# A change to a kernel

A Trainium2 kernel in raw Bass. Each change is traced through the code before it is run; then its result is given, and at the end why.

## The inputs

From the reference program:

~~~python
kernel_name = 'mk_gnn_resnorm_d2_gnn_r8_3a8b81'
~~~

The reference program's inputs, by name, type and shape:

~~~text
x: float32 [1250, 512]
src: int32 [21250]
dst: int32 [21250]
edge_attr_20: float32 [21250, 20]
edge_attr_3: float32 [21250, 3]
edge_weight: float32 [21250]
L0_gnn_Ws_self: float32 [3, 512, 512]
L0_gnn_Ws_neigh: float32 [3, 512, 512]
L0_gnn_bs: float32 [3, 512]
L1_gnn_W_in2f_s: float32 [128, 128]
L1_gnn_W_in2f_v: float32 [128, 128]
L1_gnn_Wf1: float32 [20, 128]
L1_gnn_bf1: float32 [128]
L1_gnn_Wf2: float32 [128, 768]
L1_gnn_bf2: float32 [768]
L1_gnn_W1_s: float32 [256, 128]
L1_gnn_W1_v: float32 [256, 128]
L1_gnn_W2_s: float32 [128, 128]
L1_gnn_W2_v: float32 [128, 128]
~~~

## The kernel

This version passes the check below. Parts that the changes do not touch are left out, as marked.

~~~python
from contextlib import ExitStack
import concourse.bass as bass
from concourse import mybir
F32 = mybir.dt.float32
F32R = mybir.dt.float32r
BF16 = mybir.dt.bfloat16
I32 = mybir.dt.int32
I16 = mybir.dt.int16
ALU = mybir.AluOpType
ACT = mybir.ActivationFunctionType
AX = mybir.AxisListType
P = 128
LN_EPS = 1e-5
PI = 3.141592653589793
Y0 = (1.0 / (4.0 * PI)) ** 0.5
Y1 = (3.0 / (4.0 * PI)) ** 0.5
REC = 32
C_ONE, C_CUT, C_DIR, C_DST, C_OWN = 20, 21, 22, 25, 26
NF = C_ONE + 1
M_SCALED, M_SA, M_SB, M_VA, M_ALL = 0, 1, 2, 3, 6
N_SUMS = 8
def plan(n_nodes, n_edges):
    nb = -(-n_nodes // P)
    gt = 4
    gsz = gt * P
    groups = (n_edges + nb * (gsz - 1)) // gsz
    groups += 1 - groups % 2
    ep = max(k for k in range(1, P + 1) if n_edges % k == 0)
    return nb, gt, gsz, groups, ep, n_edges // ep
def over_groups(engine, groups, body):
    body(0, 0)
    body(1, 1)
    with engine.Fori(0, (groups - 5) // 2, 1) as i:
        body(2 * i + 2, 0)
        body(2 * i + 3, 1)
    body(groups - 3, 0)
    body(groups - 2, 1)
    body(groups - 1, 0)
def gnn_resnorm(nc, x, src, dst, edge_f, edge_r, edge_w, ws_self, ws_neigh, bs,
                w_in_s, w_in_v, wf1, bf1, w_f2, bf2, w1_s, w1_v, w2_s, w2_v, out):
    N, D = x.shape
    E = src.shape[0]
    LAYERS = ws_self.shape[0]
    C = w_in_s.shape[0]
    K = D // P
    NB, GT, GSZ, G, EP, ET = plan(N, E)
    T = G * GT
    NP = NB * P
    TAIL = N - (NB - 1) * P
    SH = GSZ.bit_length() - 1
    SLICES = [(s, min(s + 512, NP)) for s in range(0, NP, 512)]
    ST = 5
    assert C == P and D == 4 * P and ET % (2 * ST) == 0 and GSZ == 1 << SH and LAYERS == 3
    slots = nc.dram_tensor("edge_slots", (P * T, REC), F32, kind="Internal").ap()
    table = nc.dram_tensor("node_rows", (NP, D), F32, kind="Internal").ap()
    with ExitStack() as ctx:
        def sb(name, shape, dt=F32):
            return ctx.enter_context(nc.sbuf_tensor(name, shape, dt))
        def sem(name):
            return ctx.enter_context(nc.semaphore(name))
        def at(offset, name, shape, dt=F32):
            return nc.alloc_sbuf_tensor_at(name, shape, dt, offset=offset)
        ps = ctx.enter_context(nc.psum_tensor("ps", [P, 8, 512], F32))
        psf = ps[:, :, :].rearrange("p b n -> p (b n)")
        bias = sb("bias", [P, D])
        WIN = sb("WIN", [P, 2, P])
# ... lines 67 to 99 left out
        R_AT = -(-nc.sbuf_base // 64) * 64
        R_HT = R_AT + 4 * NB * NP
        R_G = R_HT + 8 * K * NP
        R_WS = R_G + 8 * NB * D
        R_WN = R_WS + 8 * K * D
        R_RAW = R_WN + 8 * K * D
        assert R_RAW + 4 * K * D + 4 * ET <= nc.sbuf_usable_end, (R_RAW + 4 * K * D + 4 * ET, nc.sbuf_usable_end)
        AT = at(R_AT, "AT", [P, NB * NP])
        AT_r = at(R_AT, "AT_r", [P, NB, NP], F32R)
        AT_rounded = AT_r[:, :, :].rearrange("p j n -> p (j n)")
        HT = at(R_HT, "HT", [P, 2, K, NP], F32R)
        S0 = at(R_HT + 4 * K * NP, "S0", [P, K, NP])
        GN = at(R_G, "GN", [P, 2, NB, D], F32R)
        Ws = at(R_WS, "Ws", [P, 2, K, D], F32R)
        Wn = at(R_WN, "Wn", [P, 2, K, D], F32R)
        raw = at(R_RAW, "raw", [P, K, D])
# ... lines 116 to 126 left out
        row_i = at(R_RAW + 4 * K * D, "row_i", [EP, ET], I32)[:, :]
        r_raw = ht[:, 0:3 * ET]
        r_sq = ht[:, 3 * ET:6 * ET]
        dst_i = ht[:, 6 * ET:7 * ET].bitcast(I32)
        src_i = ht[:, 7 * ET:8 * ET].bitcast(I32)
        w_raw = ht[:, 8 * ET:9 * ET]
        blk_i = ht[:, 9 * ET:10 * ET].bitcast(I32)
        blk_f = ht[:, 10 * ET:11 * ET]
        place_f = ht[:, 11 * ET:12 * ET]
        place_i = ht[:, 12 * ET:13 * ET].bitcast(I32)
        place_lo = ht[:, 13 * ET:14 * ET].bitcast(I32)
        place_hi = ht[:, 14 * ET:15 * ET].bitcast(I32)
        norm = ht[:, 15 * ET:18 * ET]
        SHARE = T // 4
        shares = (x_in[:, :, :].rearrange("p u n -> p (u n)")[:, 0:SHARE * REC],
                  tmp[:, :, :, :].rearrange("p a b n -> p (a b n)")[:, 0:SHARE * REC])
        oh_dst = at(R_WN, "oh_dst", [P, 4, NP], BF16)
        oh_own = at(R_WN + 8 * NP, "oh_own", [P, 4, P], BF16)
        DH = 5
        deg_hots = at(R_WN, "deg_hots", [EP, DH, NP], BF16)
        degrees = tmp[0:1, :, :, :].rearrange("p a b d -> p (a b d)")[:, 0:NP]
        NC = 1024
        counts_sb = x_in[:, :, :].rearrange("p u n -> p (u n)")
        X = at(R_WN, "X", [P, NB, D])
        XT = at(R_HT + 4 * K * NP, "XT", [P, K, NP])
        TAB = at(R_AT + 4 * K * NP, "TAB", [P, K, NP])
        NA = N_SUMS * P
        agg = at(R_AT, "agg", [P, NB * NA])
        o = R_AT + 4 * NB * NA
        WF = at(o, "WF", [P, 2, 4, P], F32R)
        W1 = at(o + 4096, "W1", [P, 2, 2, P])
# ... lines 158 to 185 left out
        hot = at(o, "hot", [P, 4, P], F32R)
        o += 16 * P
        dots = x_in[:, :, 0:3 * P].rearrange("p u (i f) -> p u i f", i=3)
        msg = at(R_G + 4 * T * REC, "msg", [P, 4, M_ALL, P])
        assert 4 * T * REC + 16 * M_ALL * P <= 8 * NB * D
        assert o <= R_G
        half_agg = NB * NA // 2
        assert half_agg == K * NP
        agg_t = at(R_HT, "agg_t", [P, 2, 8, P])
        sv = at(R_HT + 8192, "sv", [P, 2, 4, P])
        s_tmp = at(R_HT + 12288, "s_tmp", [P, 2, 3, P])
        s = {name: sem(name) for name in (
            "edges_loaded", "x_loaded_0", "x_loaded_1", "x_loaded_2", "x_loaded_3", "weights_loaded",
            "edge_weights_loaded", "raw_loaded", "bias_loaded", "w_hi", "w_split", "pads_written",
            "consts_made", "zeroed", "sort_step", "counts_ready", "blocks_known", "totals_ready", "edge_copied", "norm_sq",
            "norm_ready", "staged", "scattered_0", "scattered_1", "rec_loaded_0", "rec_loaded_1", "rec_split",
            "one_hots", "tile_summed", "block_added", "counts_copied", "counts_added", "deg_hots", "deg_summed", "deg_copied", "deg_ready", "inv_ready",
            "max_ready", "max_turned", "many_ready", "h_turned", "ht_hi", "ht_done", "g_ready", "g_hi",
            "g_done", "own_ready", "own_copied", "dense_ready", "mean_ready", "dense_step", "h_ready", "z_ready", "x_turned", "xt_copied", "var_ready", "std_ready", "x1_ready", "table_ready", "table_copied",
            "table_written", "prep", "staged_f", "f_turned", "ft_copied", "hid_ready",
            "hid_abs", "hid_exp", "hid_ln", "hid_done", "w_ready", "msg_ready", "dot_step", "dot_begun", "act_turns", "hid_full", "hid_hi", "vb_hi", "vb_lo", "rec_hi",
            "va_ready", "edges_summed", "agg_added", "agg_zeroed", "filter_prep", "idx_copied",
            "turns", "agg_turned", "agg_copied", "s_ready", "s_step", "v_copied", "sv_ready", "o_ready",
            "z_step", "out_ready", "written")}
        gathered = [[sem(f"gathered_{h}_{k}") for k in range(GT)] for h in range(2)]
        block = ctx.enter_context(nc.Block())
        def atleast(eng, semaphore, value):
            if not isinstance(value, int) or value > 0:
                eng.wait_ge(semaphore, value)
        class Chain:
            def __init__(self, eng, semaphore):
                self.eng, self.semaphore, self.n = eng, semaphore, 0
            def __call__(self, instruction):
                instruction.then_inc(self.semaphore, 1)
                self.n += 1
                self.eng.wait_ge(self.semaphore, self.n)
        PREPARED = 11
        SORTED = 24
        HALVES = ET // ST
        @block.sync
        def _(sp):
            sp.dma_start(dst_i, dst.rearrange("(p t) -> p t", p=EP)).then_inc(s["edges_loaded"], 16)
# ... lines 228 to 230 left out
            sp.dma_start(f_raw, edge_f.rearrange("(p t) c -> p (t c)", p=EP)).then_inc(s["edges_loaded"], 16)
            sp.dma_start(raw[:, :, :], ws_neigh[0, :, :].rearrange("(k p) n -> p k n", p=P)).then_inc(s["raw_loaded"], 16)
            def load_x(b, load):
                n = P if b < NB - 1 else TAIL
                sp.dma_start(x_in[0:n, load % 4, :], x[b * P:b * P + n, :]).then_inc(s[f"x_loaded_{load % 4}"], 16)
# ... lines 236 to 240 left out
            for i in range(4):
                sp.dma_start(slot_rows[:, i * n:(i + 1) * n], pads[:, :]).then_inc(s["pads_written"], 16)
            sp.wait_ge(s["zeroed"], 3)
            for buf, w in ((WIN[:, 0, :], w_in_s), (WIN[:, 1, :], w_in_v), *((wf1_raw[q:q + NF - 1, :], wf1) for q in range(0, P, 32)),
                           *((wf1_raw[q + NF - 1:q + NF, :], bf1.rearrange("(a f) -> a f", a=1))
                             for q in range(0, P, 32))):
                sp.dma_start(buf, w).then_inc(s["weights_loaded"], 16)
            sp.dma_start(bias[:, :], bs[0:1, :].to_broadcast([P, D])).then_inc(s["bias_loaded"], 16)
            sp.wait_ge(s["w_split"], 1)
            sp.dma_start(raw[:, :, :], ws_self[0, :, :].rearrange("(k p) n -> p k n", p=P)).then_inc(s["raw_loaded"], 16)
            for b in range(4, NB):
                sp.wait_ge(s["h_turned"], b - 3)
                load_x(b, b)
            sp.wait_ge(s["scattered_0"], 16 * ST * (HALVES // 2))
            sp.wait_ge(s["scattered_1"], 16 * ST * (HALVES // 2))
            sp.wait_ge(s["h_turned"], NB)
            sp.wait_ge(s["deg_ready"], 1)
            for i in range(4):
                if i >= 2:
                    sp.wait_ge(s["rec_split"], 2 * (i - 1))
                sp.dma_start(shares[i % 2], slot_rows[:, i * SHARE * REC:(i + 1) * SHARE * REC]).then_inc(s[f"rec_loaded_{i % 2}"], 16)
            with sp.Fori(0, LAYERS - 1, 1) as i:
                for u, w in ((0, ws_neigh), (1, ws_self)):
                    sp.wait_ge(s["w_split"], 2 * i + 2 + u)
                    sp.dma_start(raw[:, :, :], w[bass.ds(i + 1, 1), :, :].rearrange("a (k p) n -> p (a k) n", p=P)
                                 ).then_inc(s["raw_loaded"], 16)
                sp.wait_ge(s["dense_step"], 2 * NB * i + 2 * NB)
                sp.dma_start(bias[:, :], bs[bass.ds(i + 1, 1), :].to_broadcast([P, D])).then_inc(s["bias_loaded"], 16)
            for b in range(4):
                load_x(b, NB + b)
            for b in range(4, NB):
                sp.wait_ge(s["z_ready"], b - 3)
                load_x(b, NB + b)
            sp.wait_ge(s["dense_ready"], LAYERS * NB)
            for buf, w in ((rec[:, :], slot_rows), (wf2_raw[:, :], w_f2),
                           (W1[:, 0, :, :], w1_s.rearrange("(f u) c -> f u c", u=2)),
# ... lines 277 to 292 left out
        def _(pool):
# ... lines 294 to 303 left out
                               pattern=[[1, P]], channel_multiplier=-1).then_inc(s["consts_made"], 1)
            pool.affine_select(out=sel3[:, :], in_=sel3[:, :], compare_op=ALU.not_equal, fill=1.0, base=0,
                               pattern=[[-1, 3]], channel_multiplier=1).then_inc(s["consts_made"], 1)
            pool.iota(iota_g[:, :, :], pattern=[[1, G], [0, NB]], base=0, channel_multiplier=0,
                      allow_small_or_imprecise_dtypes=True).then_inc(s["consts_made"], 1)
            pool.iota(iota_n[:, :], pattern=[[1, NP]], base=0, channel_multiplier=0).then_inc(s["consts_made"], 1)
            pool.wait_ge(s["pads_written"], 64)
            with pool.Fori(0, HALVES // 2, 1) as i:
                for h in range(2):
                    pool.wait_ge(s["staged"], 4 * i + 2 * h + 2)
                    pool.sem_inc(s["turns"], 1)
                    for k in range(ST):
                        pool.indirect_dma_start(
                            out=slots[:, :], out_offset=bass.IndirectOffsetOnAxis(ap=stage_idx[:, h, k:k + 1], axis=0),
                            in_=stage[:, h, k, :], in_offset=None).then_inc(s[f"scattered_{h}"], 16)
            pool.wait_ge(s["blocks_known"], 1)
            pool.wait_ge(s["many_ready"], 1)
            pool.wait_ge(s["prep"], 1)
            def add_counts(g, h, counts):
                pool.wait_ge(s["counts_copied"], g + 1)
                atleast(pool, s["counts_added"], g)
                pool.sem_inc(s["turns"], 1)
                b = nc.gpsimd.value_load(group_block[0:1, bass.ds(g, 1)], min_val=0, max_val=NB - 1)
                a = counts[:, bass.ds(b * NP, NC)]
                pool.tensor_tensor(a, a.bitcast(F32), counts_sb[:, h * NC:(h + 1) * NC], ALU.add).then_inc(s["counts_added"], 1)
            too_many = nc.gpsimd.value_load(many[0:1, 0:1], min_val=0, max_val=1)
            with pool.If(too_many):
                over_groups(pool, G, lambda g, h: add_counts(g, h, AT))
            with pool.Else():
                over_groups(pool, G, lambda g, h: add_counts(g, h, AT_rounded))
            pool.wait_ge(s["rec_split"], 9)
            def copy_index(g, h):
                atleast(pool, s["msg_ready"], 16 * (g - 1))
                pool.tensor_copy(gather_idx[:, h, :], dst_idx[:, bass.ds(g * GT, GT)]).then_inc(s["idx_copied"], 1)
                pool.wait_ge(s["idx_copied"], g + 1)
                pool.sem_inc(s["turns"], 1)
            def gather(h, k):
                pool.indirect_dma_start(
                    out=rows[:, h, k, :], out_offset=None, in_=table[:, :],
                    in_offset=bass.IndirectOffsetOnAxis(ap=gather_idx[:, h, k:k + 1], axis=0),
                ).then_inc(gathered[h][k], 16)
            def edge_group(g, h):
                left = G - 1 - g if isinstance(g, int) else G
                if left >= 1:
                    copy_index(g + 1, 1 - h)
# ... lines 349 to 361 left out
            def split_features(g):
                pool.tensor_tensor(rec_f[:, :, 2:4, 0:NF],
                                   rec[:, bass.ds(g * GT * REC, GT * REC)].rearrange("p (k u c) -> p k u c", u=1, c=REC)
                                   [:, :, :, 0:NF].to_broadcast([P, GT, 2, NF]),
                                   rec_hi[:, :, :].rearrange("p k (u c) -> p k u c", u=1).bitcast(F32)
                                   .to_broadcast([P, GT, 2, NF]), ALU.subtract).then_inc(s["staged_f"], 1)
            def split_hidden(g, h):
                pool.wait_ge(s["hid_hi"], g + 1)
                pool.tensor_tensor(hid[:, h, 1, :], h_full, hid[:, h, 0, :].bitcast(F32), ALU.subtract
                                   ).then_inc(s["hid_done"], 1)
            pool.wait_ge(s["dense_ready"], LAYERS * NB)
            pool.memset(agg[:, 0:half_agg], 0.0).then_inc(s["agg_zeroed"], 1)
            pool.wait_ge(s["rec_hi"], 1)
            split_features(0)
# ... lines 376 to 385 left out
        def _(act):
# ... lines 387 to 392 left out
            act.wait_ge(s["norm_sq"], 1)
            act.activation(norm[:, 0:ET], norm[:, ET:2 * ET], ACT.Sqrt).then_inc(s["norm_ready"], 1)
            act.preload_act_table_set("natural_log_exp_and_others")
            def w_hi(w, n):
                act.wait_ge(s["raw_loaded"], 16 * (n + 1))
                act.activation(w[:, 0, :, :], raw[:, :, :], ACT.Copy).then_inc(s["w_hi"], 1)
            def ht_hi(b, done):
                act.wait_ge(s["h_turned"], done + 1)
                act.activation(HT[:, 0, :, b * P:(b + 1) * P], ps[:, b % 2, :].rearrange("p (k n) -> p k n", k=K),
                               ACT.Copy).then_inc(s["ht_hi"], 1)
            def g_hi(b, done):
                act.wait_ge(s["g_ready"], done + 1)
                act.activation(GN[:, 0, b, :], ps[:, 2 + b % 2, :], ACT.Copy).then_inc(s["g_hi"], 1)
            w_hi(Wn, 0)
            act.wait_ge(s["sort_step"], SORTED)
            def copy_own(b):
                act.wait_ge(s["own_ready"], b + 1)
                act.activation(S0[:, :, b * P:(b + 1) * P], ps[:, 2 + b % 2, :].rearrange("p (k n) -> p k n", k=K),
                               ACT.Copy).then_inc(s["own_copied"], 1)
# ... lines 412 to 418 left out
            act.wait_ge(s["deg_summed"], ET)
            act.activation(degrees, psf[0:1, 2048:2048 + NP], ACT.Copy).then_inc(s["deg_copied"], 1)
            def copy_counts(g, h):
                act.wait_ge(s["tile_summed"], GT * (g + 1))
                atleast(act, s["counts_added"], g - 1)
                act.activation(counts_sb[:, h * NC:(h + 1) * NC], psf[:, 1536 * h:1536 * h + NC], ACT.Copy
                               ).then_inc(s["counts_copied"], 1)
            act.wait_ge(s["rec_split"], 9)
            over_groups(act, G, copy_counts)
            act.wait_ge(s["tile_summed"], T)
# ... lines 429 to 442 left out
            def stage_features(g):
                atleast(act, s["f_turned"], g)
                atleast(act, s["staged_f"], g)
                act.activation(rec_hi[:, :, :],
                               rec[:, bass.ds(g * GT * REC, GT * REC)].rearrange("p (k c) -> p k c", c=REC)[:, :, 0:NF],
                               ACT.Copy).then_inc(s["rec_hi"], 1)
                act.wait_ge(s["rec_hi"], 2 * g + 1)
                act.activation(rec_f[:, :, 0:2, 0:NF], rec_hi[:, :, :].rearrange("p k (u c) -> p k u c", u=1)
                               .bitcast(F32).to_broadcast([P, GT, 2, NF]), ACT.Copy).then_inc(s["rec_hi"], 1)
            for b in range(NB + 1):
# ... lines 453 to 456 left out
                if b == NB:
                    act.wait_ge(s["edge_weights_loaded"], 16 * 7)
                    act.wait_ge(s["filter_prep"], 7)
                    stage_features(0)
                if b >= 1:
# ... lines 462 to 465 left out
            def copy_features(g):
                act.wait_ge(s["f_turned"], g + 1)
                atleast(act, s["hid_ready"], g)
                act.activation(f_t, ps[:, 0, :], ACT.Copy).then_inc(s["ft_copied"], 1)
            def hid_1(g):
                act.wait_ge(s["hid_ready"], g + 1)
                act.activation(h_abs, ps[:, 1, :].rearrange("p (u f) -> p u f", f=P), ACT.Abs).then_inc(s["hid_abs"], 1)
                act.wait_ge(s["hid_abs"], g + 1)
                act.activation(h_exp.rearrange("p (u f) -> p u f", f=P), h_abs, ACT.Exp, scale=-1.0).then_inc(s["hid_exp"], 1)
            def hid_2(g):
                act.wait_ge(s["hid_exp"], g + 1)
                act.activation(h_ln, h_exp, ACT.Ln, bias=half[:, :], scale=0.5).then_inc(s["hid_ln"], 1)
            def hid_hi(g, h):
                act.wait_ge(s["hid_full"], g + 1)
                atleast(act, s["w_ready"], GT * (g - 1))
                act.activation(hid[:, h, 0, :], h_full, ACT.Copy).then_inc(s["hid_hi"], 1)
            def gathered_all(g, h):
                return 16 * (g // 2 + 1) if isinstance(g, int) else 8 * g + (16 if h == 0 else 8)
            def begin_dot(g, h, k):
                n = g * GT + k
                act.wait_ge(gathered[h][k], gathered_all(g, h))
                act.sem_inc(s["act_turns"], 1)
                act.activation(dots[:, k, 0, :], rows[:, h, k, P:2 * P], ACT.Copy,
                               scale=rec[:, bass.ds(n * REC + C_DIR, 1)]).then_inc(s["dot_begun"], 1)
            def direct(g, h, k):
                n = g * GT + k
                act.wait_ge(s["msg_ready"], 4 * n + 2)
                act.activation(vb_hi[:, k, :, :], vb[:, k, :, :], ACT.Copy).then_inc(s["vb_hi"], 1)
                for i in range(3):
                    act.activation(msg[:, k, M_VA + i, :], msg[:, k, M_SCALED, :], ACT.Copy,
                                   scale=rec[:, bass.ds(n * REC + C_DIR + i, 1)]).then_inc(s["va_ready"], 1)
            def group(g, h):
                left = G - 1 - g if isinstance(g, int) else G
# ... lines 499 to 528 left out
            def copy_agg(b):
                act.wait_ge(s["agg_turned"], b + 1)
                if b >= 2:
                    act.wait_ge(s["s_ready"], b - 1)
                for u in range(2):
                    act.activation(agg_t[:, b % 2, 4 * u:4 * u + 4, :],
                                   ps[:, u, :].rearrange("p (m n) -> p m n", m=4), ACT.Copy).then_inc(s["agg_copied"], 1)
# ... lines 536 to 554 left out
        def _(dve):
            v = nc.vector
            v.memset(pads[:, :], 0.0).then_inc(s["zeroed"], 1)
            dve.wait_ge(s["zeroed"], 1)
            v.memset(pads[:, :].rearrange("p (t c) -> p t c", c=REC)[:, :, C_OWN], -1.0).then_inc(s["zeroed"], 1)
            v.memset(wf1_raw[:, :], 0.0).then_inc(s["zeroed"], 1)
            v.memset(ones[:, :], 1.0).then_inc(s["zeroed"], 1)
# ... lines 562 to 566 left out
            v.memset(er[:, :, C_ONE], 1.0).then_inc(s["zeroed"], 1)
            v.memset(er[:, :, C_OWN + 1:REC], 0.0).then_inc(s["zeroed"], 1)
            step = Chain(dve, s["sort_step"])
            step(v.memset(all_ones, 1.0))
# ... lines 571 to 582 left out
            counts = small[0:EP, 0, :]
            v.tensor_tensor(counts, bucket_end[:, 1:NB + 1], bucket_end[:, 0:NB], ALU.subtract).then_inc(s["counts_ready"], 1)
            r3 = lambda a: a.rearrange("p (t c) -> p t c", c=3)
            step(v.tensor_tensor(r_sq, r_raw, r_raw, ALU.mult))
# ... lines 587 to 607 left out
            step(v.scalar_tensor_tensor(out=row_i, in0=place_lo, scalar=float(T), in1=place_hi,
                                        op0=ALU.mult, op1=ALU.add))
            dve.wait_ge(s["norm_ready"], 1)
            step(v.reciprocal(norm[:, 2 * ET:3 * ET], norm[:, 0:ET]))
            step(v.tensor_tensor(er[:, :, C_DIR:C_DIR + 3], r3(r_raw),
# ... lines 613 to 616 left out
            def w_lo(w, n):
                dve.wait_ge(s["w_hi"], n + 1)
                v.tensor_tensor(w[:, 1, :, :], raw[:, :, :], w[:, 0, :, :].bitcast(F32), ALU.subtract).then_inc(s["w_split"], 1)
            def ht_lo(b, u, done):
                dve.wait_ge(s["ht_hi"], done + 1)
                v.tensor_tensor(HT[:, 1, :, bass.ds(b * P, P)], ps[:, u, :].rearrange("p (k n) -> p k n", k=K),
                                HT[:, 0, :, bass.ds(b * P, P)].bitcast(F32), ALU.subtract).then_inc(s["ht_done"], 1)
            def g_lo(b, u, done):
                dve.wait_ge(s["g_hi"], done + 1)
                v.tensor_tensor(GN[:, 1, bass.ds(b, 1), :], ps[:, 2 + u:3 + u, :],
                                GN[:, 0, bass.ds(b, 1), :].bitcast(F32), ALU.subtract).then_inc(s["g_done"], 1)
            def stage_edges(i, h):
                atleast(dve, s[f"scattered_{h}"], 16 * ST * i)
                v.tensor_copy(stage[:, h, :, :].rearrange("p k c -> p (k c)"),
                              E_rec[:, bass.ds((i * 2 + h) * (ST * REC), ST * REC)]).then_inc(s["staged"], 1)
                v.tensor_copy(stage_idx[:, h, :], row_i[:, bass.ds((i * 2 + h) * ST, ST)]).then_inc(s["staged"], 1)
            stage_edges(0, 0)
            stage_edges(0, 1)
# ... lines 635 to 643 left out
            PER = ET // left // DH * DH
            def degree_hots(t, k):
                atleast(dve, s["deg_summed"], t - DH + 1)
                v.tensor_scalar(deg_hots[:, k % DH, :], iota_n[0:EP, :], E_rec[:, bass.ds(t * REC + C_DST, 1)], None,
                                ALU.is_equal).then_inc(s["deg_hots"], 1)
# ... lines 649 to 658 left out
            for k in range(left * PER, ET):
                degree_hots(k, k)
            dve.wait_ge(s["deg_ready"], 1)
            step(v.tensor_scalar(small[:, 8, :], ps[:, 7, 0:NB], 1.0, None, ALU.max))
            v.reciprocal(inv_deg[:, :], small[:, 8, :]).then_inc(s["inv_ready"], 1)
            v.tensor_reduce(small[:, 9, 0:1], small[:, 8, :], axis=AX.X, op=ALU.max).then_inc(s["max_ready"], 1)
            dve.wait_ge(s["max_turned"], 1)
            step(v.tensor_reduce(degree_row[:, :], ps[0:1, 6, 0:P], axis=AX.X, op=ALU.max))
            v.tensor_scalar(many[:, :], degree_row[:, :], 4096.0, None, ALU.is_gt).then_inc(s["many_ready"], 1)
            step(v.tensor_tensor(iota_g[:, :, :], iota_g[:, :, :],
                                 g_end[0:1, :].rearrange("p (a b) -> p a b", a=1).to_broadcast([1, G, NB]), ALU.is_ge))
            step(v.tensor_reduce(blocks_before[:, :], iota_g[:, :, :], axis=AX.X, op=ALU.add))
            v.tensor_scalar(group_block[:, :], blocks_before[:, :], float(NB - 1), None, ALU.min).then_inc(s["blocks_known"], 1)
            dve.wait_ge(s["blocks_known"], 1)
            assert NB <= 16
            step(v.scalar_tensor_tensor(out=pair_block[:, 0:G - 1], in0=group_block[:, 1:G], scalar=16.0,
                                        in1=group_block[:, 0:G - 1], op0=ALU.mult, op1=ALU.add))
            dve.wait_ge(s["many_ready"], 1)
            too_many = v.value_load(many[0:1, 0:1], min_val=0, max_val=1)
            with v.If(too_many):
                v.memset(AT[:, :], 0.0).then_inc(s["prep"], 1)
            with v.Else():
                v.memset(AT_rounded.bitcast(F32), 0.0).then_inc(s["prep"], 1)
            dve.wait_ge(s["scattered_0"], 16 * ST * (HALVES // 2))
            dve.wait_ge(s["scattered_1"], 16 * ST * (HALVES // 2))
            for i in range(4):
                sh = shares[i % 2].rearrange("p (t c) -> p t c", c=REC)
                dve.wait_ge(s[f"rec_loaded_{i % 2}"], 16 * (i // 2 + 1))
                v.tensor_copy(dst_f[:, i * SHARE:(i + 1) * SHARE], sh[:, :, C_DST]).then_inc(s["rec_split"], 1)
                v.tensor_copy(own_f[:, i * SHARE:(i + 1) * SHARE], sh[:, :, C_OWN]).then_inc(s["rec_split"], 1)
            dve.wait_ge(s["rec_split"], 8)
            v.tensor_copy(dst_idx[:, :], dst_f[:, :]).then_inc(s["rec_split"], 1)
            dve.wait_ge(s["prep"], 1)
            dve.wait_ge(s["g_ready"], NB)
            def one_hots(g):
                for k in range(GT):
                    t = g * GT + k
                    atleast(dve, s["tile_summed"], t - 3)
                    v.tensor_scalar(oh_dst[:, k % 4, :], iota_n[:, :], dst_f[:, bass.ds(t, 1)], None,
                                    ALU.is_equal).then_inc(s["one_hots"], 1)
                    v.tensor_scalar(oh_own[:, k % 4, :], iota_n[:, 0:P], own_f[:, bass.ds(t, 1)], None,
                                    ALU.is_equal).then_inc(s["one_hots"], 1)
            def add_block(g, h, counts):
                dve.wait_ge(s["tile_summed"], GT * (g + 1))
                atleast(dve, s["block_added"], g)
                b = v.value_load(group_block[0:1, bass.ds(g, 1)], min_val=0, max_val=NB - 1)
                a = counts[:, bass.ds(b * NP + NC, NP - NC)]
                v.tensor_tensor(a, a.bitcast(F32), psf[:, 1536 * h + NC:1536 * h + NP], ALU.add).then_inc(s["block_added"], 1)
            def count_group(g, h, counts):
                one_hots(g)
                if not (isinstance(g, int) and g == 0):
                    add_block(g - 1, 1 - h, counts)
# ... lines 711 to 718 left out
            def combine(l, b):
                dve.wait_ge(s["bias_loaded"], 16 * l + 16)
                dve.wait_ge(s["dense_ready"], l * NB + b + 1)
                pd = 4 + 2 * (b % 2)
                v.scalar_tensor_tensor(out=tmp[:, b % 2, 0, :], in0=ps[:, pd + 1, :], scalar=inv_deg[:, b:b + 1],
                                       in1=bias[:, :], op0=ALU.mult, op1=ALU.add).then_inc(s["dense_step"], 1)
                dve.wait_ge(s["dense_step"], l * (2 * NB) + 2 * b + 1)
                blocks = lambda a: a.rearrange("p (k n) -> p k n", k=K)
                own = S0[:, :, b * P:(b + 1) * P] if isinstance(l, int) and l == 0 else blocks(ps[:, pd, :])
                v.tensor_tensor(blocks(tmp[:, b % 2, 1, :]), blocks(tmp[:, b % 2, 0, :]), own, ALU.add
                                ).then_inc(s["dense_step"], 1)
            dve.wait_ge(s["weights_loaded"], 160)
            c = C ** -0.5
            v.tensor_scalar(WIN[:, :, :], WIN[:, :, :], c, None, ALU.mult).then_inc(s["prep"], 1)
            for i in range(LAYERS - 1):
                w_lo(Wn, 2 * i + 2)
# ... lines 735 to 756 left out
            for b in range(NB):
                v.tensor_scalar(X[:, b, :], X[:, b, :], mv[:, b, 0:1], rstd[:, 2, b:b + 1], ALU.subtract, ALU.mult
                                ).then_inc(s["x1_ready"], 1)
            v.memset(rec_f[:, :, :, :], 0.0).then_inc(s["filter_prep"], 1)
            v.tensor_copy(wf1_part[:, 0, :], wf1_raw[:, :]).then_inc(s["filter_prep"], 1)
            dve.wait_ge(s["filter_prep"], 2)
            v.tensor_tensor(wf1_part[:, 1, :], wf1_raw[:, :], wf1_part[:, 0, :].bitcast(F32), ALU.subtract
                            ).then_inc(s["filter_prep"], 1)
            dve.wait_ge(s["filter_prep"], 3)
            for q in range(4):
                v.tensor_copy(WF1[32 * q:32 * q + 32, :], wf1_part[32 * q:32 * q + 32, q % 2, :].bitcast(F32)
                              ).then_inc(s["filter_prep"], 1)
            dve.wait_ge(s["edge_weights_loaded"], 16 * 7)
            pair = lambda a, lo: a[:, lo:lo + 2 * P].rearrange("p (f u) -> p u f", u=2)
            k3 = 3.0 ** -0.5
            for j, (lo, u, scale) in enumerate(((2 * P, 0, Y1), (0, 0, Y0), (0, 1, Y1 * k3), (2 * P, 1, Y0))):
                v.tensor_scalar(wf2[:, j, :], pair(wf2_raw, lo)[:, u, :], scale, None, ALU.mult).then_inc(s["prep"], 1)
                step(v.tensor_scalar(bf_perm[:, j, :], pair(bf_raw, lo)[:, u, :], scale, None, ALU.mult))
            bfp = bf_perm.rearrange("p j f -> p (j f)")
# ... lines 776 to 782 left out
            v.scalar_tensor_tensor(out=bf3[:, :], in0=bf_rest[:, 1, :], scalar=sel3[:, 2:3], in1=bf_rest[:, 0, :],
                                   op0=ALU.mult, op1=ALU.add).then_inc(s["prep"], 1)
            for wt, scale in ((W1[:, :, :, :], (2 * C) ** -0.5), (W2[:, :, :], c)):
                v.tensor_scalar(wt, wt, scale, None, ALU.mult).then_inc(s["prep"], 1)
            dve.wait_ge(s["prep"], 9)
            v.tensor_copy(WF[:, 0, :, :], wf2[:, :, :]).then_inc(s["prep"], 1)
            dve.wait_ge(s["prep"], 10)
            v.tensor_tensor(WF[:, 1, :, :], wf2[:, :, :], WF[:, 0, :, :].bitcast(F32), ALU.subtract).then_inc(s["prep"], 1)
            def finish_hidden(g):
                dve.wait_ge(s["hid_ln"], g + 1)
                atleast(dve, s["hid_hi"], g)
                atleast(dve, s["hid_done"], g)
                v.scalar_tensor_tensor(out=h_full, in0=ps[:, 1, :], scalar=0.0, in1=h_ln,
                                       op0=ALU.max, op1=ALU.add).then_inc(s["hid_full"], 1)
            finish_hidden(0)
            dve.wait_ge(s["table_written"], 16 * NB)
            v.memset(agg[:, half_agg:], 0.0).then_inc(s["agg_zeroed"], 1)
            dve.wait_ge(s["agg_zeroed"], 2)
            dve.wait_ge(s["x1_ready"], NB)
            def messages(g, h, k):
# ... lines 803 to 829 left out
            def add_sums(g, h):
                dve.wait_ge(s["edges_summed"], GT * (g + 1))
                atleast(dve, s["agg_added"], g)
                if isinstance(g, int):
                    b = v.value_load(group_block[0:1, g:g + 1], min_val=0, max_val=NB - 1)
                elif h == 1:
                    two["blocks"] = v.value_load(pair_block[0:1, bass.ds(g, 1)], min_val=0, max_val=17 * (NB - 1))
                    b = (two["blocks"] & 15).with_bounds(min_val=0, max_val=NB - 1)
                else:
                    b = (two["blocks"] >> 4).with_bounds(min_val=0, max_val=NB - 1)
                a = agg[:, bass.ds(b * NA, NA)]
                v.tensor_tensor(a, a, psf[:, (4 + 2 * h) * 512:(6 + 2 * h) * 512], ALU.add).then_inc(s["agg_added"], 1)
            def edge_group(g, h):
                is_first = isinstance(g, int) and g == 0
                is_last = isinstance(g, int) and g == G - 1
                messages(g, h, 0)
                messages(g, h, 1)
                if not is_last:
                    finish_hidden(g + 1)
                messages(g, h, 2)
                if not is_first:
                    add_sums(g - 1, 1 - h)
                messages(g, h, 3)
            over_groups(v, G, edge_group)
            add_sums(G - 1, (G - 1) % 2)
            def softplus(b):
                dve.wait_ge(s["s_step"], 3 * b + 3)
                dve.wait_ge(s["v_copied"], b + 1)
                if b >= 2:
                    dve.wait_ge(s["o_ready"], b - 1)
                v.scalar_tensor_tensor(out=sv[:, b % 2, 0, :], in0=ps[:, 2 + b % 2, 0:P], scalar=0.0,
                                       in1=s_tmp[:, b % 2, 2, :], op0=ALU.max, op1=ALU.add).then_inc(s["sv_ready"], 1)
            def residual(b):
                dve.wait_ge(s["o_ready"], b + 1)
                po = ps[:, 4 + b % 2, :]
                n = b * 4
                v.tensor_tensor(X[:, b, 0:P], X[:, b, 0:P], po[:, 0:P], ALU.add).then_inc(s["z_step"], 1)
                xv = X[:, b, P:].rearrange("p (f i) -> p i f", i=3)
                v.tensor_tensor(xv, xv, po[:, P:].rearrange("p (i f) -> p i f", i=3), ALU.add).then_inc(s["z_step"], 1)
                dve.wait_ge(s["z_step"], n + 2)
                v.bn_stats(stats[:, b, :], X[:, b, :]).then_inc(s["z_step"], 1)
                dve.wait_ge(s["z_step"], n + 3)
                v.bn_aggr(mv[:, b, :], stats[:, b, :]).then_inc(s["z_step"], 1)
# ... lines 873 to 885 left out
        def _(pe):
# ... lines 887 to 891 left out
            mm(ps[0:EP, 7, 0:NB], lower[0:EP, 0:EP], counts, start=True, stop=True)
            mm(ps[:, 7, 16:16 + NB], ones[0:EP, :], counts, start=True, stop=True).then_inc(s["totals_ready"], 1)
            def turn(source, b, ready):
                for f, a in enumerate(source):
                    last = nc.tensor.transpose(ps[:, b % 2, f * P:(f + 1) * P], a, ident[:, :])
                last.then_inc(s[ready], 1)
            split = ((0, 0), (0, 1), (1, 0))
            def rows_times(bank, b, w):
                for j, (x_part, w_part) in enumerate(split):
                    for f in range(K):
                        last = mm(ps[:, bank, :], HT[:, x_part, f, b * P:(b + 1) * P], w[:, w_part, f, :],
                                  start=(j == 0 and f == 0), stop=(j == 2 and f == K - 1))
                return last
            def times_neighbours(b, done):
                pe.wait_ge(s["ht_done"], done + 1)
                atleast(pe, s["g_done"], done - 1)
                rows_times(2 + b % 2, b, Wn).then_inc(s["g_ready"], 1)
            def times_own(b):
                pe.wait_ge(s["w_split"], 2)
                atleast(pe, s["own_copied"], b - 1)
                rows_times(2 + b % 2, b, Ws).then_inc(s["own_ready"], 1)
            pe.wait_ge(s["w_split"], 1)
            for b in range(NB + 1):
                if b < NB:
# ... lines 916 to 920 left out
            def sum_degrees(t, k, first, last):
                pe.wait_ge(s["deg_hots"], t + 1)
                for a, z in SLICES:
                    done = mm(psf[0:1, 2048 + a:2048 + z], ones_bf[0:EP, 0:1], deg_hots[:, k, a:z], start=first, stop=last)
                done.then_inc(s["deg_summed"], 1)
            def some_degrees(first, end):
                with pe.Fori(first, end, 1) as i:
                    for k in range(DH):
                        sum_degrees(i * DH + k, k, False, False)
# ... lines 930 to 940 left out
            for b in range(NB):
                last = mm(ps[:, 7, b:b + 1], degrees[:, b * P:(b + 1) * P], ones[0:1, 0:1], start=True, stop=True)
            last.then_inc(s["deg_ready"], 1)
            pe.wait_ge(s["max_ready"], 1)
            nc.tensor.transpose(ps[0:1, 6, 0:P], small[:, 9, 0:1], ident[:, :]).then_inc(s["max_turned"], 1)
            pe.wait_ge(s["g_done"], NB)
            def count_group(g, h):
                atleast(pe, s["block_added"], g - 1)
                atleast(pe, s["counts_copied"], g - 1)
                for k in range(GT):
                    pe.wait_ge(s["one_hots"], 2 * GT * g + 2 * k + 2)
                    for a, z in SLICES:
                        last = mm(psf[:, 1536 * h + a:1536 * h + z], oh_own[:, k % 4, :], oh_dst[:, k % 4, a:z],
                                  start=(k == 0), stop=(k == GT - 1))
                    last.then_inc(s["tile_summed"], 1)
            over_groups(pe, G, count_group)
            pe.wait_ge(s["many_ready"], 1)
            pe.wait_ge(s["block_added"], G)
            pe.wait_ge(s["counts_added"], G)
# ... lines 960 to 974 left out
            def dense_block(l, b):
                atleast(pe, s["dense_step"], l * (2 * NB) + (2 * b - 2 if b >= 2 else 0))
                if l == 0:
                    mean_block(5 + 2 * (b % 2), b, "dense_ready")
                else:
                    mean_block(5 + 2 * (b % 2), b, "mean_ready")
                    rows_times(4 + 2 * (b % 2), b, Ws).then_inc(s["dense_ready"], 1)
            pe.wait_ge(s["w_split"], 2)
            for i in range(LAYERS - 1):
                def turn_relu(b):
                    pe.wait_ge(s["h_ready"], NB * i + b + 1)
                    pe.wait_ge(s["ht_done"], NB * i + NB + b - 1)
                    turn([tmp[:, b % 2, 0, f * P:(f + 1) * P] for f in range(K)], b, "h_turned")
                pe.wait_ge(s["g_done"], NB * i + NB)
                pe.wait_ge(s["w_split"], 2 * i + 2)
                for b in range(NB):
                    dense_block(i, b)
                    if b >= 1:
                        turn_relu(b - 1)
                turn_relu(NB - 1)
                pe.wait_ge(s["w_split"], 2 * i + 3)
                for b in range(NB):
                    times_neighbours(b, NB * i + NB + b)
            pe.wait_ge(s["g_done"], NB * LAYERS)
            pe.wait_ge(s["w_split"], 2 * LAYERS)
            for b in range(NB):
                dense_block(LAYERS - 1, b)
            pe.wait_ge(s["prep"], 2)
            for b in range(NB + 1):
                if b < NB:
# ... lines 1005 to 1015 left out
            def turn_features(g):
                pe.wait_ge(s["rec_hi"], 2 * g + 2)
                pe.wait_ge(s["staged_f"], g + 1)
                atleast(pe, s["ft_copied"], g)
                for k in range(GT):
                    last = nc.tensor.transpose(ps[:, 0, k * P:(k + 1) * P],
                                               rec_f[:, k, :, :].rearrange("p u c -> p (u c)"), ident[:, :])
                last.then_inc(s["f_turned"], 1)
            def hidden(g):
                pe.wait_ge(s["ft_copied"], g + 1)
                atleast(pe, s["hid_full"], g)
                mm(ps[:, 1, :], WF1[:, :], f_t, start=True, stop=True).then_inc(s["hid_ready"], 1)
            def weights(g, h, k):
                if k == 0:
                    pe.wait_ge(s["hid_done"], g + 1)
                mm(ps[:, 2 + k % 2, :], ones3[:, :], bf3[:, :], start=True, stop=False)
                for j, (h_part, w_part) in enumerate(split):
                    last = mm(ps[:, 2 + k % 2, :], hid[:, h, h_part, k * P:(k + 1) * P], WF[:, w_part, :, :],
                              start=False, stop=(j == 2))
                last.then_inc(s["w_ready"], 1)
            def sums(g, h, k):
                n = g * GT + k
                pe.wait_ge(s["va_ready"], 3 * n + 3)
                if k == 0:
                    atleast(pe, s["agg_added"], g - 1)
# ... lines 1041 to 1048 left out
                mm(ps[:, bank + 1, P:], own, vb_lo[:, k, :, :], start=False, stop=last_k,
                   skip_group_check=True).then_inc(s["edges_summed"], 1)
            def edge_group(g, h):
                left = G - 1 - g if isinstance(g, int) else G
# ... lines 1053 to 1066 left out
            pe.wait_ge(s["table_copied"], NB)
            pe.wait_ge(s["filter_prep"], 7)
            turn_features(0)
            hidden(0)
# ... lines 1071 to 1079 left out
            def turn_agg(b):
                if b >= 1:
                    pe.wait_ge(s["agg_copied"], 2 * b)
                for m in range(8):
                    last = nc.tensor.transpose(ps[:, m // 4, (m % 4) * P:(m % 4 + 1) * P], ag[:, b, m, :], ident[:, :])
                last.then_inc(s["agg_turned"], 1)
            def mix(b):
                pe.wait_ge(s["agg_copied"], 2 * b + 2)
                if b >= 2:
                    pe.wait_ge(s["sv_ready"], b - 1)
                a = agg_t[:, b % 2, :, :]
                pb = ps[:, 2 + b % 2, :]
                mm(pb[:, 0:P], W1[:, 0, 0, :], a[:, 0, :], start=True, stop=False)
                mm(pb[:, 0:P], W1[:, 0, 1, :], a[:, 1, :], start=False, stop=True)
                mm(pb[:, P:], W1[:, 1, 0, :], a[:, 2:5, :], start=True, stop=False)
                mm(pb[:, P:], W1[:, 1, 1, :], a[:, 5:8, :], start=False, stop=True).then_inc(s["s_ready"], 1)
            def project(b):
                pe.wait_ge(s["sv_ready"], b + 1)
                if b >= 2:
                    pe.wait_ge(s["z_step"], 4 * (b - 1))
                for m in range(4):
                    last = mm(ps[:, 4 + b % 2, m * P:(m + 1) * P], sv[:, b % 2, m, :], W2[:, min(m, 1), :],
                              start=True, stop=True)
                last.then_inc(s["o_ready"], 1)
# ... lines 1104 to 1111 left out
INS = ("x", "src", "dst", "edge_attr_20", "edge_attr_3", "edge_weight",
# ... lines 1113 to 1115 left out
def kernel(**inputs):
# ... lines 1117 to 1121 left out
    for name in INS:
        a = np.ascontiguousarray(inputs[name])
        arrays[f"in_{name}"] = a
        args.append(nc.dram_tensor(f"in_{name}", a.shape, mybir.dt.from_np(a.dtype), kind="ExternalInput").ap())
    shape = inputs["x"].shape
    out = nc.dram_tensor("out", shape, F32, kind="ExternalOutput").ap()
# ... lines 1128 to 1131 left out
~~~

## The check

Each version is built for the chip and then run in the instruction-level simulator with its race detector on. The run must end, and the outputs must be finite and agree with the reference within bounds. A version can fail by a data race, a semaphore race, a deadlock, NaN or inf, wrong values, a read of memory that it has not written, or a refusal by the build. The simulator fills memory that was never written with NaN and refuses most reads of bytes that still belong to an earlier tile.

## Change 1, to the kernel above

~~~diff
--- before.py
+++ after.py
@@ -139,6 +139,7 @@
         norm = ht[:, 15 * ET:18 * ET]
         SHARE = T // 4
         shares = (x_in[:, :, :].rearrange("p u n -> p (u n)")[:, 0:SHARE * REC],
+                  raw[:, :, :].rearrange("p k n -> p (k n)")[:, 0:SHARE * REC],
                   tmp[:, :, :, :].rearrange("p a b n -> p (a b n)")[:, 0:SHARE * REC])
         oh_dst = at(R_WN, "oh_dst", [P, 4, NP], BF16)
         oh_own = at(R_WN + 8 * NP, "oh_own", [P, 4, P], BF16)
@@ -198,17 +199,19 @@
             "edges_loaded", "x_loaded_0", "x_loaded_1", "x_loaded_2", "x_loaded_3", "weights_loaded",
             "edge_weights_loaded", "raw_loaded", "bias_loaded", "w_hi", "w_split", "pads_written",
             "consts_made", "zeroed", "sort_step", "counts_ready", "blocks_known", "totals_ready", "edge_copied", "norm_sq",
-            "norm_ready", "staged", "scattered_0", "scattered_1", "rec_loaded_0", "rec_loaded_1", "rec_split",
+            "norm_ready", "staged", "scattered_0", "scattered_1", "rec_loaded_0", "rec_loaded_1", "rec_loaded_2", "rec_split",
             "one_hots", "tile_summed", "block_added", "counts_copied", "counts_added", "deg_hots", "deg_summed", "deg_copied", "deg_ready", "inv_ready",
             "max_ready", "max_turned", "many_ready", "h_turned", "ht_hi", "ht_done", "g_ready", "g_hi",
             "g_done", "own_ready", "own_copied", "dense_ready", "mean_ready", "dense_step", "h_ready", "z_ready", "x_turned", "xt_copied", "var_ready", "std_ready", "x1_ready", "table_ready", "table_copied",
             "table_written", "prep", "staged_f", "f_turned", "ft_copied", "hid_ready",
             "hid_abs", "hid_exp", "hid_ln", "hid_done", "w_ready", "msg_ready", "dot_step", "dot_begun", "act_turns", "hid_full", "hid_hi", "vb_hi", "vb_lo", "rec_hi",
-            "va_ready", "edges_summed", "agg_added", "agg_zeroed", "filter_prep", "idx_copied",
+            "va_ready", "edges_summed", "agg_added", "agg_zeroed", "at_zeroed", "filter_prep", "idx_copied",
             "turns", "agg_turned", "agg_copied", "s_ready", "s_step", "v_copied", "sv_ready", "o_ready",
             "z_step", "out_ready", "written")}
         gathered = [[sem(f"gathered_{h}_{k}") for k in range(GT)] for h in range(2)]
         block = ctx.enter_context(nc.Block())
+        def at_columns(counts, a, z):
+            return counts.rearrange("p (j n) -> p j n", j=NB)[:, :, a:z]
         def atleast(eng, semaphore, value):
             if not isinstance(value, int) or value > 0:
                 eng.wait_ge(semaphore, value)
@@ -254,11 +257,14 @@
             sp.wait_ge(s["scattered_0"], 16 * ST * (HALVES // 2))
             sp.wait_ge(s["scattered_1"], 16 * ST * (HALVES // 2))
             sp.wait_ge(s["h_turned"], NB)
-            sp.wait_ge(s["deg_ready"], 1)
+            sp.wait_ge(s["w_split"], 2)
             for i in range(4):
-                if i >= 2:
-                    sp.wait_ge(s["rec_split"], 2 * (i - 1))
-                sp.dma_start(shares[i % 2], slot_rows[:, i * SHARE * REC:(i + 1) * SHARE * REC]).then_inc(s[f"rec_loaded_{i % 2}"], 16)
+                if i == 2:
+                    sp.wait_ge(s["deg_ready"], 1)
+                if i == 3:
+                    sp.wait_ge(s["rec_split"], 2)
+                sp.dma_start(shares[i % 3], slot_rows[:, i * SHARE * REC:(i + 1) * SHARE * REC]).then_inc(s[f"rec_loaded_{i % 3}"], 16)
+            sp.wait_ge(s["rec_split"], 4)
             with sp.Fori(0, LAYERS - 1, 1) as i:
                 for u, w in ((0, ws_neigh), (1, ws_self)):
                     sp.wait_ge(s["w_split"], 2 * i + 2 + u)
@@ -316,9 +322,8 @@
                         pool.indirect_dma_start(
                             out=slots[:, :], out_offset=bass.IndirectOffsetOnAxis(ap=stage_idx[:, h, k:k + 1], axis=0),
                             in_=stage[:, h, k, :], in_offset=None).then_inc(s[f"scattered_{h}"], 16)
+            pool.wait_ge(s["many_ready"], 1)
             pool.wait_ge(s["blocks_known"], 1)
-            pool.wait_ge(s["many_ready"], 1)
-            pool.wait_ge(s["prep"], 1)
             def add_counts(g, h, counts):
                 pool.wait_ge(s["counts_copied"], g + 1)
                 atleast(pool, s["counts_added"], g)
@@ -328,8 +333,12 @@
                 pool.tensor_tensor(a, a.bitcast(F32), counts_sb[:, h * NC:(h + 1) * NC], ALU.add).then_inc(s["counts_added"], 1)
             too_many = nc.gpsimd.value_load(many[0:1, 0:1], min_val=0, max_val=1)
             with pool.If(too_many):
+                pool.memset(at_columns(AT[:, :], 0, NC), 0.0).then_inc(s["at_zeroed"], 1)
+                pool.wait_ge(s["at_zeroed"], 1)
                 over_groups(pool, G, lambda g, h: add_counts(g, h, AT))
             with pool.Else():
+                pool.memset(at_columns(AT_rounded, 0, NC).bitcast(F32), 0.0).then_inc(s["at_zeroed"], 1)
+                pool.wait_ge(s["at_zeroed"], 1)
                 over_groups(pool, G, lambda g, h: add_counts(g, h, AT_rounded))
             pool.wait_ge(s["rec_split"], 9)
             def copy_index(g, h):
@@ -676,14 +685,14 @@
             dve.wait_ge(s["many_ready"], 1)
             too_many = v.value_load(many[0:1, 0:1], min_val=0, max_val=1)
             with v.If(too_many):
-                v.memset(AT[:, :], 0.0).then_inc(s["prep"], 1)
+                v.memset(at_columns(AT[:, :], NC, NP), 0.0).then_inc(s["prep"], 1)
             with v.Else():
-                v.memset(AT_rounded.bitcast(F32), 0.0).then_inc(s["prep"], 1)
+                v.memset(at_columns(AT_rounded, NC, NP).bitcast(F32), 0.0).then_inc(s["prep"], 1)
             dve.wait_ge(s["scattered_0"], 16 * ST * (HALVES // 2))
             dve.wait_ge(s["scattered_1"], 16 * ST * (HALVES // 2))
             for i in range(4):
-                sh = shares[i % 2].rearrange("p (t c) -> p t c", c=REC)
-                dve.wait_ge(s[f"rec_loaded_{i % 2}"], 16 * (i // 2 + 1))
+                sh = shares[i % 3].rearrange("p (t c) -> p t c", c=REC)
+                dve.wait_ge(s[f"rec_loaded_{i % 3}"], 16 * (i // 3 + 1))
                 v.tensor_copy(dst_f[:, i * SHARE:(i + 1) * SHARE], sh[:, :, C_DST]).then_inc(s["rec_split"], 1)
                 v.tensor_copy(own_f[:, i * SHARE:(i + 1) * SHARE], sh[:, :, C_OWN]).then_inc(s["rec_split"], 1)
             dve.wait_ge(s["rec_split"], 8)
~~~

### Trace

1. The diff, hunk by hunk.
 - `shares` grows from two views to three: `x_in`, `raw`, `tmp`, each `[:, 0:SHARE * REC]`.
 - New semaphores `rec_loaded_2` and `at_zeroed`; new helper `at_columns`.
 - SP: the wait on `deg_ready` before share 0 becomes `w_split >= 2`. `deg_ready` moves to i == 2, `rec_split >= 2` stands at i == 3, indices go modulo 3, and `rec_split >= 4` follows the loop.
 - Pool: the `blocks_known` and `many_ready` waits swap and the `prep` wait goes. Each branch gains a memset of `AT` columns 0:NC and a wait on `at_zeroed`.
 - DVE: its memset narrows to columns NC:NP; its share loop goes modulo 3.

2. Share sizes. T = G * 4, so SHARE = T // 4 = G, and a share is 32 * G fp32. `raw` is [P, K, D] with K = 4 and D = 512, which is 2048 elements or 8192 bytes. `x_in` is indexed `load % 4` with D-wide rows, so it also has 2048. G up to 64 fits either; the passing code already needs this of `x_in`. Can the view reach `row_i` at `R_RAW + 4 * K * D`? A slice within `raw` ends at or before byte 8192, where `row_i` begins, so it cannot.

3. SP and DVE counts by hand.
 - i=0: `x_in`, `rec_loaded_0` to 16; DVE waits 16 * (0 // 3 + 1) = 16, then `rec_split` reaches 2.
 - i=1: `raw`, `rec_loaded_1` to 16; DVE waits 16, `rec_split` 4.
 - i=2: `tmp`, `rec_loaded_2` to 16; DVE waits 16, `rec_split` 6.
 - i=3: `x_in` again, after `rec_split >= 2`; `rec_loaded_0` to 32; DVE waits 16 * 2 = 32, `rec_split` 8.
 The following `tensor_copy` makes 9, as the other waiters expect. Could two DMAs in flight share `rec_loaded_0`? The second is issued only after `rec_split` 2, which follows DVE's wait for the first 16. The Trainium skill warns that partial counts of two concurrent DMAs can mix; here they are never concurrent.

4. Is `raw` free when share 1 lands? Its earlier contents are `ws_neigh[0]`, then `ws_self[0]` issued after `w_split >= 1`. Readers are `w_hi` (ACT) and `w_lo` (DVE). `w_lo` waits `w_hi >= n + 1`, reads `raw`, then increments `w_split`. So `w_split` 2 means both readers of load 1 are complete, and SP waits for exactly that. DMA write against load 1: `w_hi` waited `raw_loaded >= 32`, so that load had landed.

5. Is `raw` overwritten while share 1 is still needed? The next writer is the layer loop's `ws_neigh[1]`, whose first wait is `w_split >= 2`, already true. The added `sp.wait_ge(s["rec_split"], 4)` comes before it, and counts 3 and 4 are the two DVE copies from share 1. That line closes the hazard. Its `raw_loaded` then reaches 48, which `w_hi(..., 2)` expects; the share DMA increments `rec_loaded_1`, so `raw_loaded` is undisturbed.

6. Could the new `w_split >= 2` wait form a cycle? SP loads `ws_self[0]` earlier in its own order. DVE must run `w_lo(Ws, 1)` before it waits `rec_loaded_0`. That call lies in left-out lines. Printed evidence: the first later call is `w_lo(Wn, 2)`, and `times_own` waits `w_split >= 2` while writing banks 2 and 3. The counting loop writes `psf[1536 * h ...]`, which covers banks 2 and 3 too. `copy_own` is defined in ACT ahead of the `deg_summed` wait and the counting copies. Own products in those banks therefore belong before counting, and counting needs `dst_f` from these shares. Nothing printed points to a cycle; the call's exact position is unseen.

7. What did the removed early `deg_ready` protect? `degrees` is in `tmp[0:1, ...]`, written by ACT and read by PE up to `deg_ready`. `tmp` is now share 2, and i == 2 waits `deg_ready`. For share 0 in `x_in`, the earlier readers are the transposes ending in `h_turned` NB, which is still waited. `counts_sb`, also in `x_in`, is first written by ACT after `rec_split >= 9`, past the last copy from share 3. Both `scattered` waits stand before all four reads of `slots`.

8. Column split of `AT`. With j = NB blocks of NP columns, Pool clears b*NP to b*NP+1024 of every block and DVE clears b*NP+1024 to (b+1)*NP. Together they cover all of it and do not overlap. Pool adds go to `bass.ds(b * NP, NC)`, inside Pool's part for b = 0 or NB - 1. DVE adds go to `b * NP + NC` with length NP - NC, inside DVE's part. Is the removed Pool wait on `prep` missed? Pool no longer touches a byte that DVE clears, so no; `dve.wait_ge(s["prep"], 1)` stays ahead of DVE's adds.

9. Pool's own order: memset, `at_zeroed` 1, wait 1, then adds. The skill warns that consecutive Pool instructions do not synchronise the Q7 cores; the wait handles that, and both operations keep to the same partitions anyway. Only one branch runs, so `at_zeroed` reaches 1 in either.

10. When may Pool write the `AT` region, which early scratch may overlay? The original DVE memset ran after DVE's own degree work. `many_ready` comes after every `degree_hots`, after `deg_ready` and after `max_turned`. Between it and the memset DVE writes only `iota_g`, `blocks_before`, `group_block` and `pair_block`. Pool waits `blocks_known`, after the last reads of `iota_g` and `blocks_before`; the other two are used during counting and must be outside `AT`. Might scatters still be reading `stage` inside `AT`? The old memset ran before DVE's final `scattered` waits, so a `stage` there would already have raced in the passing version. Swapping the Pool waits changes nothing, as both must hold before `value_load`.

11. Readers of `AT`. PE waits `block_added >= G` and `counts_added >= G`. The first follows DVE's memset through `prep`; the second follows Pool's through `at_zeroed`. Blocks with no additions are covered, since each memset spans all j. `prep` still gets one increment here, so later thresholds 2, 9, 10 and `PREPARED` are unaffected.

12. Legality. Pool memset of fp32 SBUF through a strided pattern has no PSUM operand. `bitcast(F32)` on a sliced F32R view keeps the element size and matches existing uses such as `HT[:, 0, :, bass.ds(...)].bitcast(F32)`. The semaphore total rises by two from about 105, against the 256 on the core, of which some are reserved. `many` and `group_block` are ready before Pool loads them.

13. Weighing. No fault follows from the printed lines. The riskiest new access is the share-1 DMA into `raw`, closed before by `w_split >= 2` and after by `rec_split >= 4`. Pool's clearing of `AT` comes next, closed by `many_ready`, `blocks_known` and `at_zeroed`. Residual doubt is the unseen place of `w_lo(Ws, 1)` and unseen aliases. The forecast is a pass.

Verdict before the run: it passes the check (chance of passing: 88 in 100).

### Result

The version passed the check.

## Why change 1 passed

A near version failed with a data race:

~~~text
RaceCondition: Single-core race (core 0)
WRITE(raw_56) without proper synchronization with prior op READ(raw_56) which is DVE instruction #309, but this WRITE is only synchronized with DVE instructions through #308. The current op is SDMA packets on HWDGE queue of SP (qSPDynamicHW) engines 0,1,2,3,4,5,6,7,8,9,10,11,12,13,14,15 (#36 on engine 0).
Prior Instruction I-2487 : DVE TensorCopy wait:S[rec_loaded_1]>=16 out=[dt.float32@dst_f_set+51:[[204, 128], [1, 51]]] in=[dt.float32@raw_56_set+25:[[2048, 128], [32, 51]]]  update:S[rec_split]++1
[cut]
~~~

From that version to this one:

~~~diff
--- before.py
+++ after.py
@@ -265,4 +265,5 @@
                     sp.wait_ge(s["rec_split"], 2)
                 sp.dma_start(shares[i % 3], slot_rows[:, i * SHARE * REC:(i + 1) * SHARE * REC]).then_inc(s[f"rec_loaded_{i % 3}"], 16)
+            sp.wait_ge(s["rec_split"], 4)
             with sp.Fori(0, LAYERS - 1, 1) as i:
                 for u, w in ((0, ws_neigh), (1, ws_self)):
~~~

The riskiest new access is share 1's landing in `raw`, because the layer loop reloads that buffer next. Its first wait for i = 0, u = 0 is `w_split >= 2`, already met before share 0 was issued, so it orders nothing against DVE's copies. The wait at i == 3, `rec_split >= 2`, covers only share 0's two copies.

The added `sp.wait_ge(s["rec_split"], 4)` covers counts 3 and 4, the two copies out of `raw`. The near version lacks exactly this line. Its message names the WRITE to `raw_56` on the SP queue and the prior read, DVE #309, offset 25 = `C_DST`, with ordering only through #308. #309 is the copy that brings `rec_split` to 3. That the write is the `ws_neigh` reload is likely, since the message, as cut here, prints no instruction for it; in the printed code it is the first write of `raw` after share 1's load.

The deciding rule comes from the message and the code: a DMA write must be ordered after every earlier read of those bytes. The Trainium skill's DMA page adds that DMA engines do not wait on semaphores: any semaphore wait happens on the issuing sequencer before dispatch, here SP.

In the kernel before the change `raw` held no share. On its entry side `w_split >= 2` follows both `w_lo` reads. `AT` holds because Pool and DVE clear and add to disjoint columns, and `at_zeroed` orders Pool's own work.

The trace in hindsight. The forecast was right. Step 5 decided it: it found that `w_split >= 2` was already true and that `rec_split` 3 and 4 are the reads of `raw`; the near message confirms this. Recounted: the `dst_f` row of 204 gives T = 204, so G = SHARE = 51 and a share is 1632 of 2048 elements; step 12's 105 semaphores are 97 names plus 8. Step 10 has one false detail: of `group_block` and `pair_block` only the first is read during counting. `pair_block` is written before counting and read only in `add_sums`, after it, so it has to outlast the counts in `AT` and the step's conclusion stands.

Step 6 inferred from printed evidence the place of `w_lo(Ws, 1)`, which lies in left-out lines; the pass settles that no deadlock arises. Step 10 judged overlays of `AT` partly from left-out placements, and closed the `stage` question by leaning on the passing version; the pass settles both for the checker only, and a chip run is not run.

To carry over. When a weight-staging buffer is lent to another load, check that the next reload waits for the borrower's last read, not only for a semaphore count that was already met before the loan.
